# A change to a kernel

A Trainium2 kernel in raw Bass. Each change is traced through the code before it is run; then its result is given, and at the end why.

## The inputs

The reference program's inputs, by name, type and shape:

~~~text
dense_ctx: float32 [1024, 16]
ids: int32 [1024, 32]
tbl_0: float32 [1000, 16]
tbl_1: float32 [1250, 16]
tbl_2: float32 [1000, 16]
tbl_3: float32 [125000, 16]
tbl_4: float32 [1250, 16]
tbl_5: float32 [125000, 16]
tbl_6: float32 [1000, 16]
tbl_7: float32 [1250, 16]
tbl_8: float32 [1250, 16]
tbl_9: float32 [125000, 16]
tbl_10: float32 [12500, 16]
tbl_11: float32 [12500, 16]
tbl_12: float32 [125000, 16]
tbl_13: float32 [1250, 16]
tbl_14: float32 [125000, 16]
tbl_15: float32 [125000, 16]
tbl_16: float32 [12500, 16]
tbl_17: float32 [1250, 16]
tbl_18: float32 [1000, 16]
tbl_19: float32 [12500, 16]
tbl_20: float32 [12500, 16]
tbl_21: float32 [1250, 16]
tbl_22: float32 [1000, 16]
tbl_23: float32 [1250, 16]
tbl_24: float32 [1000, 16]
tbl_25: float32 [1250, 16]
tbl_26: float32 [1000, 16]
tbl_27: float32 [1250, 16]
tbl_28: float32 [12500, 16]
tbl_29: float32 [1250, 16]
tbl_30: float32 [1000, 16]
tbl_31: float32 [1250, 16]
W_top1: float32 [208, 512]
b_top1: float32 [512]
W_top2: float32 [512, 256]
b_top2: float32 [256]
W_top3: float32 [256, 1]
L0_rec_W0: float32 [32, 32, 64]
L0_rec_W1: float32 [32, 64, 64]
L0_rec_W2: float32 [32, 64, 64]
~~~

## The kernel

This version passes the check below. Parts that the changes do not touch are left out, as marked.

~~~python
from contextlib import ExitStack
import numpy as np
import concourse.bass as bass
from concourse import mybir
F32 = mybir.dt.float32
I32 = mybir.dt.int32
BF16 = mybir.dt.bfloat16
ALU = mybir.AluOpType
ACT = mybir.ActivationFunctionType
AX_X = mybir.AxisListType.X
B, M, D = 1024, 32, 16
H = 64
P = 128
NT = B // P
SIDES, BLOCKS, ROWS = 2, 2, 32
COLS = ROWS * D
WIDE = BLOCKS * COLS
TILES = M * H // P
TILES0 = 16 * M // P
F1, F2 = 512, 256
NCTX = 16
PARTS = 3
K3 = H + NCTX
A, Bs = 0, 1
QUADS, Q = 4, 32
SLOTS = M // QUADS
TURNS = 2
V, W, X = range(3)
ROTATIONS = np.array([[1, 2, 3, 4], [6, 9, 11, 14], [12, 13, 15, 16]])
GROUPS = 16
PER_GROUP = P // GROUPS
X_ROWS = M + M // 2
PITCH = B * D + 1088
E_SHIFT = (2, 3)
LAYER0 = ((0, 0, 0), (1, 0, 1), (2, 1, 2), (3, 1, 1))
LAYER0_FIRST = ((0, 0, 0), (2, 1, 2), (1, 0, 1), (3, 1, 1))
X0_GROUPS = 3
WRAP = SLOTS
PHASES = [(0, 0, A), (0, 1, A), (0, 0, Bs), (0, 2, A), (0, 1, Bs)]
for _i in range(NT):
    PHASES += [(_i, 2, A)] if _i > 0 else []
    PHASES += [(_i + 1, 0, A)] if _i + 1 < NT else []
    PHASES += [(_i, 2, Bs)]
    if _i + 1 < NT:
        PHASES += [(_i + 1, 0, Bs), (_i + 1, 1, A), (_i + 1, 1, Bs)]
NUMBER = {ph: n for n, ph in enumerate(PHASES)}
def pool_share(i, layer, side):
    if layer == 0:
        return 0
    if i == 0:
        return 4
    if i == NT - 1 or (i == NT - 2 and layer == 2):
        return 5
    return {(1, A): 4, (1, Bs): 4, (2, A): 3, (2, Bs): 2}[layer, side]
POOL_AT = {0: (), 2: (5, 10), 3: (4, 8, 11), 4: (3, 6, 9, 11), 5: (2, 4, 6, 8, 10)}
LATE_AT = (5, 7, 9, 11)
def tile_of(turn, slot):
    return turn * SLOTS + slot % 2 * (SLOTS // 2) + slot // 2
def steps_of(i, layer, side):
    if layer == 0:
        return [("dve", tile, bank, sb) for tile, bank, sb in (LAYER0_FIRST if (i, side) == (0, A) else LAYER0)]
    share = pool_share(i, layer, side)
    dve = [("dve", tile_of(turn, s), turn, s) for turn in range(TURNS)
           for s in range(SLOTS - share if turn == 0 else SLOTS)]
    pool = [("pool", tile_of(0, s), 0, s) for s in range(SLOTS - share, SLOTS)]
    out = []
    for k, step in enumerate(dve):
        at = POOL_AT[share] if (i, layer) != (0, 1) or side else LATE_AT
        while pool and at[share - len(pool)] == k:
            out.append(pool.pop(0))
        out.append(step)
    return out
STEPS = [steps_of(*ph) for ph in PHASES]
STEP_ENDS = np.cumsum([len(s) for s in STEPS]).tolist()
DVE_STEPS = [(n, k) for n, s in enumerate(STEPS) for k, step in enumerate(s) if step[0] == "dve"]
POOL_STEPS = [(n, k) for n, s in enumerate(STEPS) for k, step in enumerate(s) if step[0] == "pool"]
DVE_COUNT = {nk: c + 1 for c, nk in enumerate(DVE_STEPS)}
POOL_COUNT = {nk: c + 1 for c, nk in enumerate(POOL_STEPS)}
def step_count(n, k):
    return STEP_ENDS[n] - len(STEPS[n]) + k + 1
def last_use(n, bank):
    return max(DVE_COUNT[n, k] for k, step in enumerate(STEPS[n]) if step[0] == "dve" and step[2] == bank)
def slot_users(i, side, slot, who, count):
    return max([count[n, k] for layer in (1, 2) for n in [NUMBER[i, layer, side]]
                for k, step in enumerate(STEPS[n]) if step[0] == who and step[3] == slot], default=0)
RING, POOL_RING, ACCS, OUTS = 6, 4, 3, 2
IN_PHASE = {(0, 1, A): 4, (0, 2, A): 6, (0, 1, Bs): 6, (0, 2, Bs): 6, (1, 1, A): 5, (1, 1, Bs): 5}
EARLY = 20
def later_gathers():
    queue = [(j, m) for j in range(2, NT) for m in range(M)]
    out = {}
    at = 0
    for i, layer, side in PHASES:
        count = {0: 0, 1: (M - EARLY) // 2, 2: EARLY // 2}[layer]
        count = IN_PHASE.get((i, layer, side), 0 if i == 0 else count)
        out[i, layer, side] = queue[at:at + count]
        at += count
    return out
LATER = later_gathers()
SUM_ROWS = [(layer, side) for layer in range(3) for side in range(SIDES)]
LAST_IN3 = Bs * BLOCKS * ROWS
SUMS = {}
for _n, _ph in enumerate(PHASES[:-1]):
    SUMS.setdefault(next(m for m in range(_n + 1, len(PHASES)) if PHASES[m][1]), []).append(_ph)
def sums_after(n, k):
    at = {1: (8,), 2: (7, 9)}[len(SUMS[n])] if n in SUMS else ()
    return [SUMS[n][at.index(k)]] if k in at else []
SUMMED = [ph for n in sorted(SUMS) for ph in SUMS[n]] + [PHASES[-1]]
H1_AT, H2_AT, Y_AT = (1, Bs, 12), (2, A, 6), (2, A, 13)
PICKED = (((0, 2), (6, 24)), ((18, 22, 26, 30),), ((4, 8), (1,)), ((7, 17, 27),), ((13, 21, 29),), ((23, 25), (31,)))
PICKS = [(0, g) for g in range(6)] + [(1, g) for g in range(4)]
LINES, PER_LINE = 125, (8, 10)
MOST = max(PER_LINE)
WHOLE = 1.5 * 2 ** 23
SPREAD_AT = (0, 1, 2, 3, 0, 1, 4, 4, 4, 4)
ACC_AT = (0, 1, 2, 0, 1, 2, 1, 2, 1, 2)
HOTS = 3
PICKED_EVEN = 3
def earlier_user(banks, q):
    return max([k + 1 for k in range(q) if banks[k] == banks[q]], default=0)
ALL_PICKED = sorted(m for group in PICKED for run in group for m in run)
GATHERED = [[m for m in range(M) if m not in [t for j, g in PICKS if j == i for run in PICKED[g] for t in run]]
            for i in range(NT)]
FIRST_GATHERS = [[m for m in GATHERED[0] if m % 2 == odd] for odd in range(2)]
FIRST_SAVES = 4
W0_LOADS = 12
LOADED_BY_ACT = (0, 2, 18, 22, 4, 8, 7, 13, 23, 25)
N_TOP_LOADS = 6
TURNED = ((0, 0, A),)
def build(nc, ids, ctx_t, tables, sel, ident, w0a, w0b, w0d, w1, w2, wt1, bt1, wt2, bt2, wt3, out):
    with ExitStack() as stack:
        def sb(name, shape, dt=F32):
            return stack.enter_context(nc.sbuf_tensor(name, shape, dt))
        def sem(name):
            return stack.enter_context(nc.semaphore(name))
        w0_sb = sb("w0_sb", [P, TILES0, H])
        w0d_sb = sb("w0d_sb", [P, H])
        w1_sb = sb("w1_sb", [P, TILES, H])
        w2_sb = sb("w2_sb", [P, TILES, H])
        wt1_sb = sb("wt1_sb", [P, 2, F1])
# ... lines 141 to 144 left out
        idx = sb("idx", [P, NT, M], I32)
        emb = sb("emb", [P, 2, M, D])
        x0rep = sb("x0rep", [P, X0_GROUPS, SLOTS, WIDE])
        lay = sb("lay", [P, SIDES, len(E_SHIFT), WIDE])
        squares = sb("squares", [P, SIDES, WIDE])
        xk_copy = sb("xk_copy", [P, SIDES, WIDE])
        z = sb("z", [P, RING, WIDE])
        z_pool = sb("z_pool", [P, POOL_RING, WIDE])
        quotient = sb("quotient", [P, len(PER_LINE), M])
        line = sb("line", [P, 2, len(PER_LINE), M], BF16)
# ... lines 155 to 169 left out
        y_last = sb("y_last", [1, P])
        flat = x0rep[:, X0_GROUPS - 1].rearrange("p s c -> p (s c)")
        lines_end = len(ALL_PICKED) * MOST * D
        lines = flat[0:LINES, 0:lines_end].rearrange("p (t c) -> p t c", c=MOST * D)
# ... lines 174 to 176 left out
        def per_line(m):
            return tables[m].shape[0] // LINES
        def of_group(g):
            group = [m for run in PICKED[g] for m in run]
            n = per_line(group[0])
            return group, len(group), n, PER_LINE.index(n)
        w0a_sb, w0b_sb = [z[:, n, 0:TILES0 * H].rearrange("p (t k) -> p t k", t=TILES0) for n in range(2)]
        xk = stack.enter_context(nc.psum_tensor("xk", [P, TURNS, WIDE], F32))
        acc = stack.enter_context(nc.psum_tensor("acc", [P, ACCS, COLS], F32))
        top = stack.enter_context(nc.psum_tensor("top", [P, COLS], F32))
        def spread_bank(q):
            k = SPREAD_AT[q]
            return xk[:, k // 2, k % 2 * COLS:(k % 2 + 1) * COLS] if k < 4 else top
        w0ab_in = sem("w0ab_in")
        w0_summed = sem("w0_summed")
        w0_twice_in = sem("w0_twice_in")
        w1_wrap_in = sem("w1_wrap_in")
        w2_wrap_in = sem("w2_wrap_in")
        w0_in = sem("w0_in")
        w1_in = sem("w1_in")
        w2_in = sem("w2_in")
        top_in = sem("top_in")
        idx_first_in = sem("idx_first_in")
        idx_second_in = sem("idx_second_in")
        idx_in = sem("idx_in")
        gathered_first = [sem(f"gathered_first{g}") for g in range(len(FIRST_GATHERS))]
        gathered = [sem(f"gathered{e}") for e in range(2)]
        saved_first = sem("saved_first")
        x0_saved = [sem(f"x0_saved{e}") for e in range(2)]
        counted = sem("counted")
        constants = sem("constants")
        quotients = sem("quotients")
        lines_known = sem("lines_known")
        rests_known = sem("rests_known")
        lines_in = [sem(f"lines_in{g}") for g in range(len(PICKED))]
        spread = sem("spread")
        hot = sem("hot")
        masked = sem("masked")
        picked = sem("picked")
        cleared_out = sem("cleared_out")
        picked_out = sem("picked_out")
        w0d_in = sem("w0d_in")
        ctx_in = sem("ctx_in")
        lay_in = [[sem(f"lay_in{side}_{n}") for n in range(len(E_SHIFT))] for side in range(SIDES)]
        rows_turned = sem("rows_turned")
        rows_copied = sem("rows_copied")
        rows_in = [sem(f"rows_in{side}") for side in range(SIDES)]
        x0_in = [[sem(f"x0_in{g}_{s}") for s in range(SLOTS)] for g in range(X0_GROUPS)]
        squares_ready = sem("squares_ready")
        xk_copied = sem("xk_copied")
# ... lines 227 to 251 left out
        x0_rows = nc.dram_tensor("x0_rows", (X_ROWS, PITCH), F32)
        w0_twice = nc.dram_tensor("w0_twice", (P // M, 2, M * TILES0 * H), F32).ap()
        w1_wrap = nc.dram_tensor("w1_wrap", (P, WRAP, H), F32)
        w2_wrap = nc.dram_tensor("w2_wrap", (P, WRAP, H), F32)
        block = stack.enter_context(nc.Block())
        def lays_before(i, side):
            return sum((j, 0, side) not in TURNED for j in range(i + 1))
        def copied_before(n):
            return sum(PHASES[m][1] < 2 for m in range(n + 1))
        def load_w0(queue, lo, hi):
            here_by = [0 * ROTATIONS[V], 0 * ROTATIONS[W], ROTATIONS[V], 0 * ROTATIONS[X]]
            there_by = [ROTATIONS[V], ROTATIONS[W], ROTATIONS[W], ROTATIONS[X]]
            for t, q in [divmod(n, P // M) for n in range(lo, hi)]:
                shift = int(there_by[t][q] - here_by[t][q])
                r = (shift - 1) // 2
                first = 0 if shift % 2 == 0 else 1
                start = int(first - here_by[t][q]) % M
                rows = w0_twice[q].rearrange("n (r t k) -> (n r) t k", r=M, t=TILES0)[start:start + M, t, :]
                tiles = w0_sb[r::PER_GROUP, 0:TILES0:TILES0 - 1, :] if shift % 2 == 0 else w0_sb[r::PER_GROUP, 1:3, :]
                queue.dma_start(tiles, rows.rearrange("(g e) k -> g e k", e=2)).then_inc(w0_in, 16)
        def make_wrap(queue, wrap, src, done):
            for at, t in ((0, TILES - WRAP // 2), (WRAP // 2, 0)):
                queue.dma_start(bass.AP(wrap, at * H, [[WRAP * H, P], [1, WRAP // 2 * H]]),
                                src[:, t:t + WRAP // 2, :].rearrange("p t k -> p (t k)")).then_inc(done, 16)
        def load_lines(queue, by_act, g):
            for m in of_group(g)[0]:
                if (m in LOADED_BY_ACT) == by_act:
                    queue.dma_start(lines[:, ALL_PICKED.index(m), 0:per_line(m) * D],
                                    tables[m].rearrange("(p j) d -> p (j d)", p=LINES)).then_inc(lines_in[g], 16)
        @block.sync
        def _(sp):
            sp.dma_start(idx[:, 0, :], ids[0:P, :]).then_inc(idx_first_in, 16)
            load_lines(sp, False, 0)
            for dst, src in ((w0a_sb, w0a), (w0b_sb, w0b)):
                sp.dma_start(dst, src).then_inc(w0ab_in, 16)
            sp.dma_start(idx[:, 1, :], ids[P:2 * P, :]).then_inc(idx_second_in, 16)
            load_lines(sp, False, 1)
            sp.wait_ge(w0_summed, 2)
            for n in range(2):
                sp.dma_start(w0_twice[:, n, :].rearrange("q (r t k) -> q r t k", r=M, t=TILES0), w0a_sb).then_inc(w0_twice_in, 16)
            for g in range(2, len(PICKED)):
                load_lines(sp, False, g)
            make_wrap(sp, w1_wrap, w1, w1_wrap_in)
            sp.dma_start(idx[:, 2:NT, :], ids[2 * P:B, :].rearrange("(t p) m -> p t m", p=P)).then_inc(idx_in, 16)
            def save_x0(i, lo, hi, row, done):
                dst = bass.AP(x0_rows, row * PITCH + i * P * D, [[D, P], [PITCH, hi - lo], [1, D]])
                sp.dma_start(dst, emb[:, i % 2, lo:hi, :]).then_inc(done, 16)
            def columns(i, side):
                return (i * SIDES + side) * WIDE
            def load_lay(i, side, n):
                src = bass.AP(x0_rows, E_SHIFT[n] * PITCH + columns(i, side),
                              [[2 * PITCH, GROUPS], [2 * PITCH, PER_GROUP], [1, WIDE]])
                sp.dma_start(lay[:, side, n, :], src).then_inc(lay_in[side][n], 16)
            def load_rows(i, side):
                if i == 0:
                    sp.wait_ge(cleared, 1)
                sp.dma_start(squares[0:M, side, :],
                             bass.AP(x0_rows, columns(i, side), [[PITCH, M], [1, WIDE]])).then_inc(rows_in[side], 16)
            def load_x0(i, side, slot):
                g = (i * SIDES + side) % X0_GROUPS
                src = bass.AP(x0_rows, slot * PITCH + columns(i, side),
                              [[2 * PITCH, GROUPS], [0, PER_GROUP], [1, WIDE]])
                sp.dma_start(x0rep[:, g, slot, :], src).then_inc(x0_in[g][slot], 16)
            def load_side(i, side):
                if i > 0:
                    sp.wait_ge(step_done, STEP_ENDS[NUMBER[i - 1, 0, side]])
                load_rows(i, side)
                load_lay(i, side, 0)
                if i > 0:
                    load_lay(i, side, 1)
                for slot in range(SLOTS):
                    bi, bs = divmod(i * SIDES + side - X0_GROUPS, SIDES)
                    if bi >= 0:
                        sp.wait_ge(z_ready, slot_users(bi, bs, slot, "dve", DVE_COUNT))
                        used = slot_users(bi, bs, slot, "pool", POOL_COUNT)
                        if used:
                            sp.wait_ge(z_pool_ready, used)
                    load_x0(i, side, slot)
                    if slot == 1 and i == 0:
                        load_lay(i, side, 1)
            def save_first(odd):
                sp.wait_ge(gathered_first[odd], 16 * len(FIRST_GATHERS[odd]))
                sp.wait_ge(picked_out, PICKED_EVEN if odd == 0 else len(PICKED))
                for lo, hi, row in ((0, M, odd), (0, X_ROWS - M, M + odd)):
                    dst = bass.AP(x0_rows, row * PITCH, [[D, P], [2 * PITCH, (hi - lo) // 2], [1, D]])
                    sp.dma_start(dst, emb[:, 0, lo + odd:hi:2, :]).then_inc(saved_first, 16)
            save_first(0)
            sp.wait_ge(w0_twice_in, 32)
            load_w0(sp, W0_LOADS, W0_LOADS + 2)
            sp.wait_ge(saved_first, 32)
            for slot in range(0, SLOTS, 2):
                load_x0(0, A, slot)
            load_w0(sp, W0_LOADS + 2, TILES0 * P // M)
            save_first(1)
            sp.wait_ge(saved_first, 64)
            for slot in range(1, SLOTS, 2):
                load_x0(0, A, slot)
                if slot == 1:
                    load_rows(0, A)
            make_wrap(sp, w2_wrap, w2, w2_wrap_in)
            load_side(0, Bs)
            sp.dma_start(wt1_sb[:, 0, :], wt1[0:P, :]).then_inc(top_in, 16)
            sp.dma_start(wt1_sb[0:K3, 1, :], wt1[P:P + K3, :]).then_inc(top_in, 16)
            sp.dma_start(wt2_sb[:], wt2.rearrange("(t p) n -> p t n", p=P)).then_inc(top_in, 16)
            sp.dma_start(wt3_sb[:], wt3).then_inc(top_in, 16)
            sp.dma_start(bt1_sb[:], bt1).then_inc(top_in, 16)
            sp.dma_start(bt2_sb[:], bt2).then_inc(top_in, 16)
            for i in range(1, NT):
                turn = (i + 1) // 2
                sp.wait_ge(gathered[i % 2], 16 * sum(len(GATHERED[j]) for j in range(i, 0, -2)))
                if i == 1:
                    sp.wait_ge(picked_out, len(PICKS))
                save_x0(i, 0, M, 0, x0_saved[i % 2])
                save_x0(i, 0, X_ROWS - M, M, x0_saved[i % 2])
                sp.wait_ge(x0_saved[i % 2], 32 * turn)
                load_side(i, A)
                load_side(i, Bs)
                if i > 1:
                    sp.wait_ge(unit_taken, 3 * (i - 2) + 3)
# ... lines 371 to 380 left out
        def _(pool):
            def gather(i, m, landed):
                pool.indirect_dma_start(
                    out=emb[:, i % 2, m, :], out_offset=None, in_=tables[m],
                    in_offset=bass.IndirectOffsetOnAxis(ap=idx[:, i, m:m + 1], axis=0),
                ).then_inc(landed, 16)
            pool.iota(ident_f[:], [[1, P]], base=0, channel_multiplier=-1, allow_small_or_imprecise_dtypes=True
                      ).then_inc(counted, 1)
            pool.iota(count_p[:], [[0, 1]], base=0, channel_multiplier=1, allow_small_or_imprecise_dtypes=True
                      ).then_inc(counted, 1)
            pool.iota(count_j[:], [[1, MOST]], base=0, channel_multiplier=0, allow_small_or_imprecise_dtypes=True
                      ).then_inc(counted, 1)
            pool.iota(from_row[:].rearrange("p (g e) -> p g e", e=PER_GROUP), [[1, GROUPS], [1, PER_GROUP]],
                      base=E_SHIFT[0] // 2, channel_multiplier=-1, allow_small_or_imprecise_dtypes=True).then_inc(counted, 1)
            pool.wait_ge(idx_first_in, 16)
            for g, group in enumerate(FIRST_GATHERS):
                for m in group:
                    gather(0, m, gathered_first[g])
            pool.wait_ge(idx_second_in, 16)
            for m in GATHERED[1]:
                gather(1, m, gathered[1])
            def gather_later(j, m):
                if m == 0:
                    if j == 2:
                        pool.wait_ge(idx_in, 16)
                        pool.wait_ge(saved_first, 16 * FIRST_SAVES)
                    else:
                        pool.wait_ge(x0_saved[j % 2], 32 * ((j - 1) // 2))
                gather(j, m, gathered[j % 2])
            for n, (i, layer, side) in enumerate(PHASES):
                if layer == 0:
                    continue
                later = LATER[i, layer, side]
                mine = [k for k, step in enumerate(STEPS[n]) if step[0] == "pool"]
                done = 0
                for c, k in enumerate(mine):
                    more = -(-len(later) * (c + 1) // len(mine))
                    for j, m in later[done:more]:
                        gather_later(j, m)
                    done = more
                    slot = STEPS[n][k][3]
                    g = i * SIDES + side
                    pool.wait_ge(x0_in[g % X0_GROUPS][slot], 16 * (g // X0_GROUPS + 1))
                    pool.wait_ge(xk_copied, copied_before(NUMBER[i, layer - 1, side]))
                    count = POOL_COUNT[n, k]
                    if count > POOL_RING:
                        pool.wait_ge(step_done, step_count(*POOL_STEPS[count - 1 - POOL_RING]))
                    pool.tensor_mul(z_pool[:, (count - 1) % POOL_RING, :], x0rep[:, g % X0_GROUPS, slot, :],
                                    xk_copy[:, side, :]).then_inc(z_pool_ready, 1)
        @block.tensor
        def _(pe):
            halves = [slice(n * H, (n + 1) * H) for n in range(2)]
            def keep_busy(count, at):
                for n in range(2 * count):
                    pe.matmul(at[halves[n % 2], :], w1_sb[:, 0, :],
                              w1_sb[:, 0:COLS // H, :].rearrange("p t k -> p (t k)"), start=True, stop=True)
            def columns_of(m, half):
                return slice(m * P + half * H, m * P + (half + 1) * H)
            def make_h1(i):
                if i == 0:
# ... lines 441 to 451 left out
            def make_h2(i):
                pe.wait_ge(unit_taken, 3 * i + 1)
                for m in range(F2 // P):
                    for k in range(F1 // P):
                        for half in range(2):
                            last = pe.matmul(top[halves[half], m * P:(m + 1) * P], wt2_sb[:, k, columns_of(m, half)],
                                             h1[:, k, :], start=(k == 0), stop=(k == F1 // P - 1))
                last.then_inc(unit_ready, 1)
            def make_y(i):
                pe.wait_ge(unit_taken, 3 * i + 2)
                for k in range(F2 // P):
                    for half in range(2):
                        last = pe.matmul(top[halves[half], 0:1], h2[:, k, halves[half]], wt3_sb[:, k:k + 1],
                                         start=(k == 0), stop=(k == F2 // P - 1))
                last.then_inc(unit_ready, 1)
            def make_last():
# ... lines 468 to 484 left out
                for k in range(F1 // P):
                    if k % 2 == 0:
                        pe.wait_ge(last_h1_act, k // 2 + 1)
                    else:
                        pe.wait_ge(last_h1_dve, k // 2 + 1)
                    for m in range(F2 // P):
# ... lines 491 to 499 left out
            def spread_lines(q):
                i, g = PICKS[q]
                group, _, _, kind = of_group(g)
                pe.wait_ge(lines_known, i + 1)
                if earlier_user(SPREAD_AT, q):
                    pe.wait_ge(hot, earlier_user(SPREAD_AT, q))
                for t, m in enumerate(group):
                    op = pe.matmul(spread_bank(q)[0:LINES, t * P:(t + 1) * P],
                                   line[:, i, kind, m:m + 1].to_broadcast([P, LINES]), ident_b[:], start=True, stop=True)
                op.then_inc(spread, 1)
            def pick(q):
                _, g = PICKS[q]
                group, _, n, _ = of_group(g)
                pe.wait_ge(lines_in[g], 16 * len(group))
                pe.wait_ge(hot, q + 1)
                if earlier_user(ACC_AT, q):
                    pe.wait_ge(cleared_out, earlier_user(ACC_AT, q))
                for t, m in enumerate(group):
                    op = pe.matmul(acc[:, ACC_AT[q], t * n * D:(t + 1) * n * D], hots[:, q % HOTS, t * P:(t + 1) * P],
                                   lines[:, ALL_PICKED.index(m), 0:n * D], start=True, stop=True)
                op.then_inc(picked, 1)
            def turn_rows(odd):
                pe.wait_ge(gathered_first[odd], 16 * len(FIRST_GATHERS[odd]))
                pe.wait_ge(picked_out, PICKED_EVEN if odd == 0 else len(PICKED))
                if odd:
                    pe.wait_ge(rows_copied, 1)
                else:
                    pe.wait_ge(hot, 4)
                for d in range(D):
                    op = pe.matmul(xk[0:M // 2, 1, d * BLOCKS * ROWS:(d + 1) * BLOCKS * ROWS], emb[:, 0, odd:M:2, d], ident_f[:, 0:BLOCKS * ROWS],
                                   start=True, stop=True)
                op.then_inc(rows_turned, 1)
            def select_rows(layout):
                pe.wait_ge(rows_copied, layout + 1)
                if layout == 0:
                    pe.wait_ge(hot, 6)
                for c in range(BLOCKS):
                    for half in range(2):
                        op = pe.matmul(xk[halves[half], layout, c * COLS:(c + 1) * COLS], select[:, halves[half]],
                                       lay[0:M // 2, A, layout, c * COLS:(c + 1) * COLS], start=True, stop=True)
                op.then_inc(xk_ready[layout], 1)
# ... lines 541 to 565 left out
            for n, (i, layer, side) in enumerate(PHASES):
# ... lines 567 to 570 left out
                if n >= ACCS:
                    pe.wait_ge(acc_taken, n - ACCS + 1)
                else:
                    pe.wait_ge(cleared_out, max(q + 1 for q in range(len(PICKS)) if ACC_AT[q] == n))
                if n == 1:
                    pe.wait_ge(w1_in, 16 * 12)
                for k, (who, tile, _, _) in enumerate(STEPS[n]):
                    if i > 0 and (layer, side, k) == H1_AT:
                        make_h1(i - 1)
                    if i > 0 and (layer, side, k) == H2_AT:
                        make_h2(i - 1)
                    if i > 0 and (layer, side, k) == Y_AT:
                        make_y(i - 1)
                    if who == "pool":
                        src = z_pool[:, (POOL_COUNT[n, k] - 1) % POOL_RING, :]
                        pe.wait_ge(z_pool_ready, POOL_COUNT[n, k])
                    else:
                        src = z[:, (DVE_COUNT[n, k] - 1) % RING, :]
                        pe.wait_ge(z_ready, DVE_COUNT[n, k])
                    last = k == len(STEPS[n]) - 1
                    if layer == 0 and last:
                        pe.wait_ge(squares_ready, i * SIDES + side + 1)
                        for c in range(BLOCKS):
                            pe.matmul(bank[c * H:(c + 1) * H, :], w0d_sb[:],
                                      squares[:, side, c * COLS:(c + 1) * COLS],
                                      start=False, stop=False)
                    for c in range(BLOCKS):
                        mm = pe.matmul(bank[c * H:(c + 1) * H, :], w[:, tile, :], src[:, c * COLS:(c + 1) * COLS],
                                       start=(k == 0), stop=last)
                    mm.then_inc(step_done, 1)
            make_last()
        @block.scalar
        def _(act):
            def load_w(dst, src, tiles, done, pieces):
                half = SLOTS // 2
                for turn, lo, hi, h, t in pieces:
                    for odd in range(2):
                        at = turn * SLOTS + odd * half
                        rows = bass.AP(src, ((odd * H + h) * tiles + t) * H,
                                       [[(PER_GROUP * tiles + 1) * H, hi - lo], [tiles * H, PER_GROUP], [1, half * H]])
                        act.dma_start(dst[lo * PER_GROUP:hi * PER_GROUP, at:at + half, :].rearrange("p t k -> p (t k)"),
                                      rows).then_inc(done, 16)
            STRAIGHT = ((0, 0, 8, 0, 0), (0, 8, 12, 0, 8), (1, 0, 4, Q, 0), (1, 4, 12, 0, 4))
            WRAPPED = ((0, 12, 16, Q, 0), (1, 12, 16, 0, 0))
            def copy_rows(odd):
                act.wait_ge(rows_turned, odd + 1)
                act.activation(lay[0:M // 2, A, odd, :].rearrange("p (b d) -> p b d", d=D),
                               xk[0:M // 2, 1, :].rearrange("p (d b) -> p b d", d=D), ACT.Copy).then_inc(rows_copied, 1)
            for g in range(len(PICKED)):
                load_lines(act, True, g)
            act.wait_ge(cleared, 1)
            act.dma_start(w0d_sb[0:M, :], w0d).then_inc(w0d_in, 16)
            act.wait_ge(w0_twice_in, 32)
            load_w0(act, 0, 8)
            copy_rows(0)
            load_w0(act, 8, W0_LOADS)
            load_w(w1_sb, w1.tensor, TILES, w1_in, STRAIGHT[:2])
            copy_rows(1)
            load_w(w1_sb, w1.tensor, TILES, w1_in, STRAIGHT[2:])
            def square(i, side):
                act.wait_ge(rows_in[side], 16 * (i + 1))
                of_side = squares[0:M, side, :]
                act.activation(of_side, of_side, ACT.Square).then_inc(squares_ready, 1)
            square(0, A)
            act.wait_ge(w1_wrap_in, 32)
            load_w(w1_sb, w1_wrap, WRAP, w1_in, WRAPPED)
            def fill_first(n):
                if PHASES[n] in TURNED:
                    return
                i, layer, side = PHASES[n]
                if layer == 0 and n:
                    square(i, side)
                if n:
                    act.wait_ge(z_ready, last_use(n - 1, 0))
                if layer == 0:
                    act.wait_ge(lay_in[side][0], 16 * lays_before(i, side))
                    src = lay[:, side, 0, :]
                else:
                    act.wait_ge(xk_copied, copied_before(NUMBER[i, layer - 1, side]))
                    src = xk_copy[:, side, :]
                act.activation(xk[:, 0, :], src, ACT.Copy).then_inc(xk_ready[0], 1)
            def fill_first_at_once(n):
                i, layer, side = PHASES[n]
                bank = acc[:, (n - 1) % ACCS, :]
                act.wait_ge(step_done, STEP_ENDS[n - 1])
                for half in range(2):
                    op = act.activation(xk[half * H:(half + 1) * H, 0, 0:COLS], bank[0:H, :], ACT.Relu)
                op.then_inc(xk_ready[0], 1)
            def fill_second(n):
                if PHASES[n] in TURNED:
                    return
                i, layer, side = PHASES[n]
                if n:
                    act.wait_ge(z_ready, last_use(n - 1, 1))
                if layer == 0:
                    act.wait_ge(lay_in[side][1], 16 * lays_before(i, side))
                    act.activation(xk[:, 1, :], lay[:, side, 1, :], ACT.Copy).then_inc(xk_ready[1], 1)
                else:
                    act.wait_ge(xk_copied, copied_before(NUMBER[i, layer - 1, side]))
                    for q in range(QUADS):
# ... lines 671 to 689 left out
            def inputs(i, rows=range(len(SUM_ROWS))):
                if i > 0:
                    act.wait_ge(unit_ready, 3 * (i - 1) + 1)
                for row in rows:
                    layer, side = SUM_ROWS[row]
                    dst = in12[layer * H:(layer + 1) * H, :] if layer < 2 else in3[0:H, :]
                    act.wait_ge(reduced, SUMMED.index((i, layer, side)) + 1)
                    for c in range(BLOCKS):
                        at = (side * BLOCKS + c) * ROWS
                        op = act.activation(dst[:, at:at + ROWS], row_sums[c * H:(c + 1) * H, i % 2, row, :], ACT.Copy)
                if row == len(SUM_ROWS) - 1:
                    op.then_inc(inputs_in, 1)
                elif row == rows[-1]:
                    op.then_inc(last_in12, 1)
            def take_h1(i):
                if i == 0:
                    act.wait_ge(top_in, 16 * N_TOP_LOADS)
                act.wait_ge(unit_ready, 3 * i + 1)
                for m in range(F1 // P):
                    op = act.activation(h1[:, m, :], top[:, m * P:(m + 1) * P], ACT.Relu,
                                        bias=bt1_sb[:, m:m + 1])
                op.then_inc(unit_taken, 1)
            def take_h2(i):
                act.wait_ge(unit_ready, 3 * i + 2)
                for m in range(F2 // P):
                    op = act.activation(h2[:, m, :], top[:, m * P:(m + 1) * P], ACT.Relu,
                                        bias=bt2_sb[:, m:m + 1])
                op.then_inc(unit_taken, 1)
            def take_y(i):
                act.wait_ge(unit_ready, 3 * i + 3)
                if i > 0:
                    act.wait_ge(y_out, 16 * i)
                act.activation(y_sb[:], top[:, 0:1], ACT.Copy).then_inc(unit_taken, 1)
            taken = 0
            for n, (i, layer, side) in enumerate(PHASES):
                short = n > 0 and PHASES[n - 1][1] == 0
                before_top = PHASES[n - 1][0] - 1 if n > 0 and PHASES[n - 1][1:] == H2_AT[:2] else None
                if before_top == -1:
                    before_top = None
                before = n - 1 if not short else 0
                if layer:
                    before = max(before, NUMBER[i, layer - 1, side] + 1)
# ... lines 732 to 743 left out
                if n == 1:
                    act.wait_ge(x0_in[0][SLOTS - 1], 16)
                    load_w(w2_sb, w2.tensor, TILES, w2_in, STRAIGHT)
                    act.wait_ge(w2_wrap_in, 32)
                    load_w(w2_sb, w2_wrap, WRAP, w2_in, WRAPPED)
                    act.dma_start(in3[H:K3, :], ctx_t[:, 0:P]).then_inc(ctx_in, 16)
# ... lines 750 to 780 left out
        def _(dve):
            dve.memset(w0d_sb[:], 0.0)
            dve.memset(squares[:], 0.0).then_inc(cleared, 1)
            dve.wait_ge(counted, 4)
            for dst, src in ((ident_b, ident_f), (ident_f, ident_f), (select, from_row)):
                dve.tensor_single_scalar(dst[:], src[:], 0.0, ALU.is_equal).then_inc(constants, 1)
            dve.wait_ge(constants, 3)
            dve.scalar_tensor_tensor(select[:], from_row[:], float(GROUPS), select[:], ALU.is_equal, ALU.add
                                     ).then_inc(constants, 1)
            def split_ids(i):
                for kind, n in enumerate(PER_LINE):
                    op = dve.tensor_scalar(quotient[:, kind, :], idx[:, i, :], (n - 1) / 2, 1 / n, ALU.subtract, ALU.mult)
                op.then_inc(quotients, 1)
                dve.wait_ge(quotients, 2 * i + 1)
                dve.tensor_single_scalar(quotient[:], quotient[:], WHOLE, ALU.add).then_inc(quotients, 1)
                dve.wait_ge(quotients, 2 * i + 2)
                dve.tensor_single_scalar(line[:, i], quotient[:], WHOLE, ALU.subtract).then_inc(lines_known, 1)
                dve.wait_ge(lines_known, i + 1)
                for kind, n in enumerate(PER_LINE):
                    op = dve.scalar_tensor_tensor(rest[:, i, kind, :], line[:, i, kind, :], -float(n), idx[:, i, :],
                                                  ALU.mult, ALU.add)
                op.then_inc(rests_known, 1)
            def find_lines(q):
                _, count, _, _ = of_group(PICKS[q][1])
                dve.wait_ge(spread, q + 1)
                if q >= HOTS:
                    dve.wait_ge(picked, q - HOTS + 1)
                dve.tensor_scalar(hots[:, q % HOTS, 0:count * P], spread_bank(q)[0:LINES, 0:count * P],
                                  count_p[0:LINES, 0:1], None, ALU.is_equal).then_inc(hot, 1)
            def run_of(tile, m):
                return tile[:, m[0]:m[-1] + 1:m[1] - m[0] if len(m) > 1 else 1]
            def find_rows(q):
                i, g = PICKS[q]
                _, _, n, kind = of_group(g)
                dve.wait_ge(rests_known, i + 1)
                at = 0
                for run in PICKED[g]:
                    shape = [P, len(run), n]
                    op = dve.tensor_tensor(mask[:, q % 2, at * n:(at + len(run)) * n].rearrange("p (t j) -> p t j", j=n),
                                           run_of(rest[:, i, kind], run).unsqueeze(2).to_broadcast(shape),
                                           count_j[:, 0:n].unsqueeze(1).to_broadcast(shape), ALU.is_equal)
                    at += len(run)
                op.then_inc(masked, 1)
            def clear_others(q):
                _, count, n, _ = of_group(PICKS[q][1])
                dve.wait_ge(picked, q + 1)
                dve.wait_ge(masked, q + 1)
                wide = count * n * D
                dve.tensor_tensor(chosen[:, q % 2, 0:wide].rearrange("p (r d) -> p r d", d=D),
                                  acc[:, ACC_AT[q], 0:wide].rearrange("p (r d) -> p r d", d=D),
                                  mask[:, q % 2, 0:count * n].unsqueeze(2).to_broadcast([P, count * n, D]), ALU.mult
                                  ).then_inc(cleared_out, 1)
            def take_rows(q):
                i, g = PICKS[q]
                _, count, n, _ = of_group(g)
                dve.wait_ge(cleared_out, q + 1)
                rows = chosen[:, q % 2, 0:count * n * D].rearrange("p (t j d) -> p t d j", j=n, d=D)
                at = 0
                for run in PICKED[g]:
                    op = dve.tensor_reduce(run_of(emb[:, i], run), rows[:, at:at + len(run)], AX_X, ALU.add)
                    at += len(run)
                op.then_inc(picked_out, 1)
            def pick_rows(q):
                clear_others(q)
                if q + 1 < len(PICKS):
                    find_rows(q + 1)
                if q + 2 < len(PICKS):
                    find_lines(q + 2)
                take_rows(q)
            dve.wait_ge(idx_first_in, 16)
            split_ids(0)
            find_lines(0)
            find_rows(0)
            find_lines(1)
            dve.wait_ge(w0ab_in, 32)
            dve.tensor_add(w0a_sb[:, 0:TILES0 - 1, :], w0a_sb[:, 0:TILES0 - 1, :], w0b_sb[:, 0:TILES0 - 1, :]
                           ).then_inc(w0_summed, 1)
            last = P - M
            dve.tensor_add(w0a_sb[0:last, TILES0 - 1, :], w0a_sb[0:last, TILES0 - 1, :],
                           w0b_sb[0:last, TILES0 - 1, :]).then_inc(w0_summed, 1)
            for q in range(7):
                if q == 3:
                    dve.wait_ge(idx_second_in, 16)
                    split_ids(1)
                pick_rows(q)
            dve.wait_ge(w0_twice_in, 32)
            between = {1: 7, 2: 8, 4: 9}
            def sum_over_d(phase):
                i, layer, side = phase
                n = NUMBER[phase]
                dve.wait_ge(acc_taken, n + 1)
                dve.tensor_reduce(row_sums[:, i % 2, SUM_ROWS.index((layer, side)), :],
                                  layer_out[:, n % OUTS, :].rearrange("p (b d) -> p b d", d=D), AX_X, ALU.add
                                  ).then_inc(reduced, 1)
            for n, (i, layer, side) in enumerate(PHASES):
                g = i * SIDES + side
                filled = [False, False]
                if n == 1:
                    pick_rows(between[len(STEPS[0])])
                    dve.wait_ge(step_done, STEP_ENDS[0])
                    for half in range(2):
                        op = dve.tensor_single_scalar(xk[half * H:(half + 1) * H, 0, COLS:WIDE], acc[H:P, 0, :], 0.0, ALU.max)
                    op.then_inc(half_filled, 1)
                    dve.wait_ge(half_filled, 1)
                mine = [(k, step) for k, step in enumerate(STEPS[n]) if step[0] == "dve"]
                for c, (k, (_, _, bank, other)) in enumerate(mine):
                    count = DVE_COUNT[n, k]
                    if n == 0 and k in between:
                        pick_rows(between[k])
                    if count > RING:
                        dve.wait_ge(step_done, step_count(*DVE_STEPS[count - 1 - RING]))
                    if not filled[bank]:
                        dve.wait_ge(xk_ready[bank], n + 1)
                        filled[bank] = True
                    if layer < 2:
                        dve.wait_ge(x0_in[g % X0_GROUPS][other], 16 * (g // X0_GROUPS + 1))
                    src = x0rep[:, g % X0_GROUPS, other, :]
                    dve.tensor_mul(z[:, (count - 1) % RING, :], xk[:, bank, :], src).then_inc(z_ready, 1)
                    for phase in sums_after(n, c):
                        sum_over_d(phase)
            n = len(PHASES) - 1
            sums = row_sums[:, (NT - 1) % 2, len(SUM_ROWS) - 1, :]
            for half in range(2):
                dve.wait_ge(last_out, half + 1)
# ... lines 905 to 916 left out
def kernel(**inputs):
# ... lines 918 to 920 left out
    f = {k: np.asarray(v) for k, v in inputs.items()}
    row = np.arange(M)
    pick = np.zeros((M, TILES + 1 + len(ROTATIONS), P), np.float32)
    for p in range(P):
# ... lines 925 to 931 left out
    there_by = ROTATIONS[[V, W, W, X]]
    assert sorted((there_by - here_by).ravel()) == list(range(1, 17)) and (there_by - here_by)[-1, -1] == 16
    here = (row + here_by[:, :, None]) % M
    there = (row + there_by[:, :, None]) % M
    w0 = f["L0_rec_W0"]
    as_w0 = lambda w: np.ascontiguousarray(w.reshape(TILES0, P, H).transpose(1, 0, 2))
    as_w = lambda w: np.ascontiguousarray(w.reshape(TILES, P, H).transpose(1, 0, 2))
    arrays = {
# ... lines 940 to 945 left out
        "w0b": as_w0(w0[there, here]),
        "w0d": np.ascontiguousarray(w0[row, row]),
        "w1": as_w(f["L0_rec_W1"]),
        "w2": as_w(f["L0_rec_W2"]),
        "wt1": f["W_top1"],
        "bt1": np.ascontiguousarray(f["b_top1"].reshape(F1 // P, P).T),
# ... lines 952 to 956 left out
    ap = {n: nc.dram_tensor(n, a.shape, mybir.dt.from_np(a.dtype), kind="ExternalInput").ap()
          for n, a in arrays.items()}
    out = nc.dram_tensor("y", (NT, P), F32, kind="ExternalOutput").ap()
    build(nc, ap["ids"], ap["ctx_t"], [ap[f"tbl_{m}"] for m in range(M)], ap["sel"], ap["ident"], ap["w0a"],
          ap["w0b"], ap["w0d"], ap["w1"], ap["w2"], ap["wt1"], ap["bt1"], ap["wt2"], ap["bt2"], ap["wt3"], out)
    r = run_bass_kernel_spmd(nc, [arrays], core_ids=[0])
    return r.results[0]["y"].reshape(B, 1)
~~~

## The check

Each version is built for the chip and then run in the instruction-level simulator with its race detector on. The run must end, and the outputs must be finite and agree with the reference within bounds. A version can fail by a data race, a semaphore race, a deadlock, NaN or inf, wrong values, a read of memory that it has not written, or a refusal by the build. The simulator fills memory that was never written with NaN and refuses most reads of bytes that still belong to an earlier tile.

## Change 1, to the kernel above

~~~diff
--- before.py
+++ after.py
@@ -84,7 +84,7 @@
     return max([count[n, k] for layer in (1, 2) for n in [NUMBER[i, layer, side]]
                 for k, step in enumerate(STEPS[n]) if step[0] == who and step[3] == slot], default=0)
 RING, POOL_RING, ACCS, OUTS = 6, 4, 3, 2
-IN_PHASE = {(0, 1, A): 4, (0, 2, A): 6, (0, 1, Bs): 6, (0, 2, Bs): 6, (1, 1, A): 5, (1, 1, Bs): 5}
+IN_PHASE = {(0, 1, A): 0, (0, 2, A): 6, (0, 1, Bs): 6, (0, 2, Bs): 6, (1, 1, A): 7, (1, 1, Bs): 7}
 EARLY = 20
 def later_gathers():
     queue = [(j, m) for j in range(2, NT) for m in range(M)]
@@ -122,7 +122,6 @@
 GATHERED = [[m for m in range(M) if m not in [t for j, g in PICKS if j == i for run in PICKED[g] for t in run]]
             for i in range(NT)]
 FIRST_GATHERS = [[m for m in GATHERED[0] if m % 2 == odd] for odd in range(2)]
-FIRST_SAVES = 4
 W0_LOADS = 12
 LOADED_BY_ACT = (0, 2, 18, 22, 4, 8, 7, 13, 23, 25)
 N_TOP_LOADS = 6
@@ -201,7 +200,7 @@
         idx_in = sem("idx_in")
         gathered_first = [sem(f"gathered_first{g}") for g in range(len(FIRST_GATHERS))]
         gathered = [sem(f"gathered{e}") for e in range(2)]
-        saved_first = sem("saved_first")
+        saved_first = [sem(f"saved_first{odd}") for odd in range(2)]
         x0_saved = [sem(f"x0_saved{e}") for e in range(2)]
         counted = sem("counted")
         constants = sem("constants")
@@ -273,6 +272,19 @@
             for at, t in ((0, TILES - WRAP // 2), (WRAP // 2, 0)):
                 queue.dma_start(bass.AP(wrap, at * H, [[WRAP * H, P], [1, WRAP // 2 * H]]),
                                 src[:, t:t + WRAP // 2, :].rearrange("p t k -> p (t k)")).then_inc(done, 16)
+        def columns(i, side):
+            return (i * SIDES + side) * WIDE
+        def load_x0(queue, i, side, slot):
+            g = (i * SIDES + side) % X0_GROUPS
+            src = bass.AP(x0_rows, slot * PITCH + columns(i, side),
+                          [[2 * PITCH, GROUPS], [0, PER_GROUP], [1, WIDE]])
+            queue.dma_start(x0rep[:, g, slot, :], src).then_inc(x0_in[g][slot], 16)
+        def save_first(queue, odd):
+            queue.wait_ge(gathered_first[odd], 16 * len(FIRST_GATHERS[odd]))
+            queue.wait_ge(picked_out, PICKED_EVEN if odd == 0 else len(PICKED))
+            for lo, hi, row in ((0, M, odd), (0, X_ROWS - M, M + odd)):
+                dst = bass.AP(x0_rows, row * PITCH, [[D, P], [2 * PITCH, (hi - lo) // 2], [1, D]])
+                queue.dma_start(dst, emb[:, 0, lo + odd:hi:2, :]).then_inc(saved_first[odd], 16)
         def load_lines(queue, by_act, g):
             for m in of_group(g)[0]:
                 if (m in LOADED_BY_ACT) == by_act:
@@ -296,8 +308,6 @@
             def save_x0(i, lo, hi, row, done):
                 dst = bass.AP(x0_rows, row * PITCH + i * P * D, [[D, P], [PITCH, hi - lo], [1, D]])
                 sp.dma_start(dst, emb[:, i % 2, lo:hi, :]).then_inc(done, 16)
-            def columns(i, side):
-                return (i * SIDES + side) * WIDE
             def load_lay(i, side, n):
                 src = bass.AP(x0_rows, E_SHIFT[n] * PITCH + columns(i, side),
                               [[2 * PITCH, GROUPS], [2 * PITCH, PER_GROUP], [1, WIDE]])
@@ -307,11 +317,6 @@
                     sp.wait_ge(cleared, 1)
                 sp.dma_start(squares[0:M, side, :],
                              bass.AP(x0_rows, columns(i, side), [[PITCH, M], [1, WIDE]])).then_inc(rows_in[side], 16)
-            def load_x0(i, side, slot):
-                g = (i * SIDES + side) % X0_GROUPS
-                src = bass.AP(x0_rows, slot * PITCH + columns(i, side),
-                              [[2 * PITCH, GROUPS], [0, PER_GROUP], [1, WIDE]])
-                sp.dma_start(x0rep[:, g, slot, :], src).then_inc(x0_in[g][slot], 16)
             def load_side(i, side):
                 if i > 0:
                     sp.wait_ge(step_done, STEP_ENDS[NUMBER[i - 1, 0, side]])
@@ -326,29 +331,20 @@
                         used = slot_users(bi, bs, slot, "pool", POOL_COUNT)
                         if used:
                             sp.wait_ge(z_pool_ready, used)
-                    load_x0(i, side, slot)
+                    load_x0(sp, i, side, slot)
                     if slot == 1 and i == 0:
                         load_lay(i, side, 1)
-            def save_first(odd):
-                sp.wait_ge(gathered_first[odd], 16 * len(FIRST_GATHERS[odd]))
-                sp.wait_ge(picked_out, PICKED_EVEN if odd == 0 else len(PICKED))
-                for lo, hi, row in ((0, M, odd), (0, X_ROWS - M, M + odd)):
-                    dst = bass.AP(x0_rows, row * PITCH, [[D, P], [2 * PITCH, (hi - lo) // 2], [1, D]])
-                    sp.dma_start(dst, emb[:, 0, lo + odd:hi:2, :]).then_inc(saved_first, 16)
-            save_first(0)
+            save_first(sp, 0)
             sp.wait_ge(w0_twice_in, 32)
             load_w0(sp, W0_LOADS, W0_LOADS + 2)
-            sp.wait_ge(saved_first, 32)
-            for slot in range(0, SLOTS, 2):
-                load_x0(0, A, slot)
+            sp.wait_ge(saved_first[0], 32)
+            for slot in (0, 2, 4):
+                load_x0(sp, 0, A, slot)
             load_w0(sp, W0_LOADS + 2, TILES0 * P // M)
-            save_first(1)
-            sp.wait_ge(saved_first, 64)
-            for slot in range(1, SLOTS, 2):
-                load_x0(0, A, slot)
-                if slot == 1:
-                    load_rows(0, A)
-            make_wrap(sp, w2_wrap, w2, w2_wrap_in)
+            sp.wait_ge(saved_first[1], 32)
+            load_rows(0, A)
+            for slot in (5, 6, 7):
+                load_x0(sp, 0, A, slot)
             load_side(0, Bs)
             sp.dma_start(wt1_sb[:, 0, :], wt1[0:P, :]).then_inc(top_in, 16)
             sp.dma_start(wt1_sb[0:K3, 1, :], wt1[P:P + K3, :]).then_inc(top_in, 16)
@@ -403,7 +399,8 @@
                 if m == 0:
                     if j == 2:
                         pool.wait_ge(idx_in, 16)
-                        pool.wait_ge(saved_first, 16 * FIRST_SAVES)
+                        for odd in range(2):
+                            pool.wait_ge(saved_first[odd], 32)
                     else:
                         pool.wait_ge(x0_saved[j % 2], 32 * ((j - 1) // 2))
                 gather(j, m, gathered[j % 2])
@@ -625,7 +622,11 @@
             copy_rows(0)
             load_w0(act, 8, W0_LOADS)
             load_w(w1_sb, w1.tensor, TILES, w1_in, STRAIGHT[:2])
+            save_first(act, 1)
             copy_rows(1)
+            act.wait_ge(saved_first[1], 32)
+            for slot in (1, 3):
+                load_x0(act, 0, A, slot)
             load_w(w1_sb, w1.tensor, TILES, w1_in, STRAIGHT[2:])
             def square(i, side):
                 act.wait_ge(rows_in[side], 16 * (i + 1))
@@ -634,6 +635,7 @@
             square(0, A)
             act.wait_ge(w1_wrap_in, 32)
             load_w(w1_sb, w1_wrap, WRAP, w1_in, WRAPPED)
+            make_wrap(act, w2_wrap, w2, w2_wrap_in)
             def fill_first(n):
                 if PHASES[n] in TURNED:
                     return
@@ -864,7 +866,7 @@
                     split_ids(1)
                 pick_rows(q)
             dve.wait_ge(w0_twice_in, 32)
-            between = {1: 7, 2: 8, 4: 9}
+            between = {(0, 1): 7, (1, 0): 8, (1, 4): 9}
             def sum_over_d(phase):
                 i, layer, side = phase
                 n = NUMBER[phase]
@@ -876,7 +878,7 @@
                 g = i * SIDES + side
                 filled = [False, False]
                 if n == 1:
-                    pick_rows(between[len(STEPS[0])])
+                    pick_rows(between[1, 0])
                     dve.wait_ge(step_done, STEP_ENDS[0])
                     for half in range(2):
                         op = dve.tensor_single_scalar(xk[half * H:(half + 1) * H, 0, COLS:WIDE], acc[H:P, 0, :], 0.0, ALU.max)
@@ -885,8 +887,8 @@
                 mine = [(k, step) for k, step in enumerate(STEPS[n]) if step[0] == "dve"]
                 for c, (k, (_, _, bank, other)) in enumerate(mine):
                     count = DVE_COUNT[n, k]
-                    if n == 0 and k in between:
-                        pick_rows(between[k])
+                    if (n, k) in between and (n, k) != (1, 0):
+                        pick_rows(between[n, k])
                     if count > RING:
                         dve.wait_ge(step_done, step_count(*DVE_STEPS[count - 1 - RING]))
                     if not filled[bank]:
~~~

### Trace

**Step 1. The hunks, in order.**
- `IN_PHASE`: the gather counts of (0,1,A), (1,1,A) and (1,1,Bs) go from 4, 5, 5 to 0, 7, 7. This touches `emb` and `gathered`.
- `FIRST_SAVES` goes, and `saved_first` becomes two semaphores.
- `columns`, `load_x0` and `save_first` move outside the block, and `load_x0` and `save_first` take a queue.
- Sync queue: it keeps `save_first(sp, 0)`, loads of slots 0, 2, 4 and then 5, 6, 7, and `load_rows(0, A)`. It loses the odd save, slots 1 and 3, and the `w2_wrap` copy.
- Pool queue: it waits on both `saved_first` semaphores for 32.
- Scalar queue: it gains `save_first(act, 1)`, slots 1 and 3, and `make_wrap(act, w2_wrap, ...)`.
- Vector queue: `between` moves `pick_rows(8)` to phase 1's start and `pick_rows(9)` to phase 1, k=4. This touches `acc` banks 1 and 2, `chosen`, `mask` and `emb[:, 1]`.

**Step 2. Do the gather counts still add up?** Two tiles of 32 ids are queued for j=2 and j=3. The new counts for j=2, in phase order, are 0 (0,1,A), 6 (0,2,A), 6 (0,1,Bs), 6 (0,2,Bs), 7 and 7, which is 32. The old counts were 4+6+6+6+5+5 = 32. Tile 3 then takes 10+10 in (1,2) and 6+6 in (2,1). With `later` empty, `more` is `-(-0 // 4)` = 0 and the pool multiplications still run. The first `gather_later(2, 0)` falls in (0,2,A). Sync needs 16·32 on `gathered[0]` before tile 2, and the pool reaches that by (1,1,Bs), which uses only `x0_in` of tile 1. That load comes earlier on sync, so no cycle forms.

**Step 3. Can the gather into `emb[:, 0]` overtake a reader?** The readers are the two saves and PE's `turn_rows`. The saves are closed by `pool.wait_ge(saved_first[odd], 32)` for both values: each semaphore gets two DMAs of 16, so 32 is the full count. The Trainium skill's DMA page says only the full increment shows that all the data has landed. For `turn_rows`, the pool has already passed `xk_copied` ≥ 1 in phase 1. That follows phase 0's products, whose operands came through `rows_turned` and `rows_copied`. The later gather is ordered behind more than the old one.

**Step 4. Does every x0 load see saved rows?** Slot s reads rows s+2g for g = 0..15, so it reads one parity only.
- Slots 0, 2, 4 reach row 34 and follow `sp.wait_ge(saved_first[0], 32)`.
- Slot 6 reaches row 36, even, and is behind that same wait.
- Slots 5 and 7 reach row 37 and follow `sp.wait_ge(saved_first[1], 32)`.
- Scalar's slots 1 and 3 reach row 33 and follow `act.wait_ge(saved_first[1], 32)`. Row 33 is M+1, written by the second DMA of the odd save.

`load_rows(0, A)` reads rows 0..31 of both parities, after both waits. `load_side(0, Bs)` reads up to row 46, again after both. The two saves write disjoint rows, so two queues do no harm.

**Step 5. Is `x0_in[0][1]` safe with two issuing queues?** Its first 16 come from the scalar queue. The next 16 come from sync for (1,Bs), group 3 % 3 = 0. Before that, sync waits `z_ready` for the users of that slot in layers 1 and 2 of (0,A), and vector waited `x0_in` ≥ 16 before those products. `z_pool_ready` covers pool users the same way. The two increments are never in flight together.

**Step 6. Could the scalar queue block itself?** Its order is `copy_rows(0)`, weights, `save_first(act, 1)`, `copy_rows(1)`, wait for `saved_first[1]`, slots 1 and 3, weights, `square(0, A)`.
- The save needs `gathered_first[1]` and `picked_out` ≥ 6. PE's `turn_rows(1)` has the same two waits, so `copy_rows(1)` gains no new kind of dependence.
- `pick_rows(0..5)` needs lines issued earlier on scalar and sync.
- `square(0, A)` needs `rows_in[0]`, which sync issues once `saved_first[1]` reaches 32; that increment does not depend on anything later on scalar.
- Vector's third product of phase 0 uses slot 1, and the scalar load of it needs nothing from phase 0.

The exact PE order of `turn_rows` among the picks is left out, but its waits are printed. No cycle appears.

**Step 7. Is `w2_wrap` written before use?** The two DMAs are now on the scalar queue ahead of the phase loop. At n=1 `act.wait_ge(w2_wrap_in, 32)` still precedes the wrapped loads, so their data has landed.

**Step 8. Do the moved picks run once each, at real steps?** Pick 7 runs at (0,1), where all four steps are vector steps. Pick 8 runs in the `n == 1` block, and `(n, k) != (1, 0)` stops a repeat. For phase 1, `LATE_AT` is (5, 7, 9, 11), so the first pool step comes after vector steps 0..4, and k=4 is a vector step. Pick 9 therefore runs.

**Step 9. Does PE overwrite an `acc` bank before it is read?** Bank 1 serves picks 1, 4, 6, 8; phase 1 waits `cleared_out` ≥ 9, which pick 8 gives before phase 1's first product. Bank 2 serves 2, 5, 7, 9; phase 2 waits for 10, which pick 9 gives at k=4. While pick 9 reads bank 2, phase 1's matmuls write bank 1, and the PSUM page of the Trainium skill lets different banks be accessed together. Lines 541–565 and 567–570 of PE are left out.

**Step 10. Does a late pick deadlock?** `pick_rows(9)` waits `picked` ≥ 10. PE's `pick(9)` needs `cleared_out` ≥ 8, from pick 7 in phase 0, and `hot` ≥ 10, from `find_lines(9)` inside pick 7. Neither needs pick 8's new place. The old code needed `pick(9)` finished before phase 1's products, so PE issues it before any wait for those. At k=4 the count is 9, so `z` slot 2 must be free; that waits on step 3, which phase 0 completes.

**Step 11. Is the storage still alive during the late picks?** `lines` lies in `x0rep` group 2, columns 0 to 20·10·16 = 3200. Group 2 is first rewritten by `load_x0` for (1,A), where bi is negative and no slot wait applies. Sync has passed `sp.wait_ge(picked_out, len(PICKS))` by then, which is 10. The same wait guards `save_x0(1, ...)`, which reads `emb[:, 1]`. The definitions of `chosen`, `mask` and `hots` are in omitted lines; nothing printed puts them on a buffer written in phase 1. `top` is unaffected, since `find_lines(9)` stays inside pick 7.

**Step 12. Does sync's wait for ten picks loop back?** Pick 9 needs phase 1's first four products, hence group 0 slots and `xk_ready`. Sync's loads of slots 0 and 2 precede that wait, and scalar's loads of slots 1 and 3 need nothing behind it, so the chain ends.

**Step 13. Forecast.** No fault was found. The riskiest new access is the late read of `acc` bank 2 by `pick_rows(9)`, closed by PE's `cleared_out` wait for 10 at phase 2. Next is scalar's load of slots 1 and 3, closed by `act.wait_ge(saved_first[1], 32)`. The remaining doubt is the unseen placement of the pick buffers and of `keep_busy`. The version is expected to pass.

Verdict before the run: it passes the check (chance of passing: 86 in 100).

### Result

The version passed the check. It also gave the right result on a Trainium2 chip.

## Why change 1 passed

A near version failed with a semaphore race:

~~~text
SemaphoreRace: Activation (I-3993) increments semaphore 116:saved_first from 32 to 48 and is not ordered after SP (I-80)'s wait for it >= 32, which can be met by SP (I-74) (incremented it to 16), SP (I-75) (incremented it to 32) and also by SP (I-75) (incremented it to 32) and this update: on hardware the wait may pass after either.
~~~

From that version to this one:

~~~diff
--- before.py
+++ after.py
@@ -123,5 +123,4 @@
             for i in range(NT)]
 FIRST_GATHERS = [[m for m in GATHERED[0] if m % 2 == odd] for odd in range(2)]
-FIRST_SAVES = 4
 W0_LOADS = 12
 LOADED_BY_ACT = (0, 2, 18, 22, 4, 8, 7, 13, 23, 25)
@@ -202,5 +201,5 @@
         gathered_first = [sem(f"gathered_first{g}") for g in range(len(FIRST_GATHERS))]
         gathered = [sem(f"gathered{e}") for e in range(2)]
-        saved_first = sem("saved_first")
+        saved_first = [sem(f"saved_first{odd}") for odd in range(2)]
         x0_saved = [sem(f"x0_saved{e}") for e in range(2)]
         counted = sem("counted")
@@ -286,5 +285,5 @@
             for lo, hi, row in ((0, M, odd), (0, X_ROWS - M, M + odd)):
                 dst = bass.AP(x0_rows, row * PITCH, [[D, P], [2 * PITCH, (hi - lo) // 2], [1, D]])
-                queue.dma_start(dst, emb[:, 0, lo + odd:hi:2, :]).then_inc(saved_first, 16)
+                queue.dma_start(dst, emb[:, 0, lo + odd:hi:2, :]).then_inc(saved_first[odd], 16)
         def load_lines(queue, by_act, g):
             for m in of_group(g)[0]:
@@ -339,9 +338,9 @@
             sp.wait_ge(w0_twice_in, 32)
             load_w0(sp, W0_LOADS, W0_LOADS + 2)
-            sp.wait_ge(saved_first, 32)
+            sp.wait_ge(saved_first[0], 32)
             for slot in (0, 2, 4):
                 load_x0(sp, 0, A, slot)
             load_w0(sp, W0_LOADS + 2, TILES0 * P // M)
-            sp.wait_ge(saved_first, 64)
+            sp.wait_ge(saved_first[1], 32)
             load_rows(0, A)
             for slot in (5, 6, 7):
@@ -401,5 +400,6 @@
                     if j == 2:
                         pool.wait_ge(idx_in, 16)
-                        pool.wait_ge(saved_first, 16 * FIRST_SAVES)
+                        for odd in range(2):
+                            pool.wait_ge(saved_first[odd], 32)
                     else:
                         pool.wait_ge(x0_saved[j % 2], 32 * ((j - 1) // 2))
@@ -625,5 +625,5 @@
             save_first(act, 1)
             copy_rows(1)
-            act.wait_ge(saved_first, 64)
+            act.wait_ge(saved_first[1], 32)
             for slot in (1, 3):
                 load_x0(act, 0, A, slot)
~~~

The odd save now goes out on the scalar queue while the even save stays on sync, so the place most likely to break was their shared count. In the near version both still added to one `saved_first`. The message shows SP's two DMAs raising it to 16 and 32, and an Activation DMA (from `save_first(act, 1)`, the only scalar code that raises `saved_first`) raising it from 32 to 48, unordered with SP's wait for 32. That wait could therefore be met by one even save plus an odd one, and the loads of slots 0, 2, 4 could read even rows that had not landed.

The passing version closes this with `saved_first = [sem(f"saved_first{odd}") for odd in range(2)]` and `.then_inc(saved_first[odd], 16)`. Each semaphore receives only its own two DMAs, 32 in all, so `sp.wait_ge(saved_first[0], 32)` means both even DMAs, and scalar's and sync's waits on `saved_first[1]` mean both odd ones.

The rule comes from the message; the DMA page agrees: with DMAs in flight together on one semaphore, a wait for less than their total can pass before the earlier one has landed. In the kernel before the change, sync issued the odd save only after its own `sp.wait_ge(saved_first, 32)`, so the count was safe there. Stale rows on a chip in the near version: not run.

The trace in hindsight. The forecast was right. Steps 3 and 4 decided it: each semaphore gets two DMAs of 16, and every load waits on the parity it reads. The trace never asked what one shared count would have done.

Step 2 is false in "Two tiles of 32 ids are queued for j=2 and j=3": NT = 8, so six tiles, j=2 to 7, are queued; its counts for tiles 2 and 3 hold.

Step 4 is false in "`load_side(0, Bs)` reads up to row 46": `load_lay(0, Bs, 1)` starts at row 3 and reaches 3 + 30 + 14 = 47. The odd save writes that row too, and the load comes after both waits, so the conclusion stands.

Steps 9 to 11 rested partly on left-out lines; the run settles those doubts for the checker.

To carry over. When one of several DMAs that share a semaphore moves to another queue, check whether every intermediate wait on that count can still be met only by the DMAs it stands for; here a semaphore per save restored that.
